# GNN message-passing kernel: placing and ordering the ring-slot table among the Pool engine's constant setup, with ScalarE as its reader

A Trainium2 kernel in raw Bass, reviewed for correctness before it was run.

## The reference

~~~python
import numpy as np
import jax
import jax.numpy as jnp
def _softmax(x, axis=-1):
    return jax.nn.softmax(x, axis=axis)
def _gelu(x):
    return jax.nn.gelu(x, approximate=True)
def _silu(x):
    return jax.nn.silu(x)
def _sigmoid(x):
    return jax.nn.sigmoid(x)
def _layernorm(x, axis=-1, eps=1e-05):
    m = jnp.mean(x, axis=axis, keepdims=True)
    v = jnp.var(x, axis=axis, keepdims=True)
    return (x - m) / jnp.sqrt(v + eps)
def _scatter_add(tgt, idx, src, axis=0):
    return tgt.at[idx].add(src)
def _segment_sum(src, seg, n):
    return jax.ops.segment_sum(src, seg, n)
kernel_name = 'mk_gnn_resnorm_d2_gnn_r8_f32ec6'
def setup_inputs(seed: int=0):
    np.random.seed(seed)
    _w = jnp.asarray
    def _rec_inputs():
        import jax
        import jax.numpy as jnp
        _gk = jax.random.key(seed)
        x = -0.0003713 + 1 * jax.random.normal(jax.random.fold_in(_gk, 1), (6250, 256), jnp.float32)
        _s = jax.random.randint(jax.random.fold_in(_gk, 2), (50000,), 0, 6250, jnp.int32)
        _d = jax.random.randint(jax.random.fold_in(_gk, 3), (50000,), 0, 6250, jnp.int32)
        _loop = jnp.arange(6250, dtype=jnp.int32)
        src = jnp.concatenate([_s, _d, _loop])
        dst = jnp.concatenate([_d, _s, _loop])
        _o = jnp.argsort(dst, stable=True)
        src = src[_o]
        dst = dst[_o]
        edge_weight1 = jax.random.uniform(jax.random.fold_in(_gk, 12), (106250, 1), jnp.float32, 0.0, 0.999998)
        return (x, src, dst, edge_weight1)
    x, src, dst, edge_weight1 = _rec_inputs()
    def _L0_gnn_setup():
        import jax, jax.numpy as jnp
        import numpy as np
        N_NODES = 6250
        DIM_H = 256
        N_EDGES = 100000
        LN_EPS = 1e-05
        def _layer_norm(x, g, b):
            mu = jnp.mean(x, axis=-1, keepdims=True)
            var = jnp.mean(jnp.square(x - mu), axis=-1, keepdims=True)
            return (x - mu) * jax.lax.rsqrt(var + LN_EPS) * g + b
        key = jax.random.key(seed)
        ks = jax.random.split(key, 12)
        d = DIM_H
        def lin(k, fan_in, fan_out):
            lim = 1.0 / np.sqrt(fan_in)
            kw, kb = jax.random.split(k)
            W = jax.random.uniform(kw, (fan_in, fan_out), jnp.float32, -lim, lim)
            b = jax.random.uniform(kb, (fan_out,), jnp.float32, -lim, lim)
            return (W, b)
        h = jax.random.normal(ks[0], (N_NODES, d), jnp.float32)
        e = jax.random.randint(ks[1], (2, N_EDGES), 0, N_NODES, jnp.int64)
        d2 = jax.random.uniform(ks[2], (N_EDGES, 1), jnp.float32)
        mW1, mb1 = lin(ks[3], 2 * d + 1, d)
        mW2, mb2 = lin(ks[4], d, d)
        ln_g = jnp.ones((d,), jnp.float32)
        ln_b = jnp.zeros((d,), jnp.float32)
        uW1, ub1 = lin(ks[5], 2 * d, d)
        uW2, ub2 = lin(ks[6], d, d)
        return {'h': h, 'e': e, 'd2': d2, 'mW1': mW1, 'mb1': mb1, 'ln_g': ln_g, 'ln_b': ln_b, 'mW2': mW2, 'mb2': mb2, 'uW1': uW1, 'ub1': ub1, 'uW2': uW2, 'ub2': ub2}
    _L0_gnn_all = _L0_gnn_setup()
    _L0_gnn_in = {k: v for k, v in _L0_gnn_all.items() if k in ('mW1', 'mb1', 'ln_g', 'ln_b', 'mW2', 'mb2', 'uW1', 'ub1', 'uW2', 'ub2')}
    del _L0_gnn_all
    def _L1_gnn_setup():
        import jax, jax.numpy as jnp
        import numpy as np
        DIM = 256
        HIDDEN = 256
        NUM_ENT = 25000
        NUM_TRI = 25000
        NUM_EDGES = 75000
        key = jax.random.key(seed)
        k1, k2, k3, k4, k5 = jax.random.split(key, 5)
        entity_emb = jax.random.normal(k1, (NUM_ENT, DIM), dtype=jnp.float32)
        src_idx = jax.random.randint(k2, (NUM_EDGES,), 0, NUM_ENT, dtype=jnp.int64)
        dst_idx = jax.random.randint(k3, (NUM_EDGES,), 0, NUM_TRI, dtype=jnp.int64)
        entity_triangle_index = jnp.stack([src_idx, dst_idx], axis=0)
        bound = 1.0 / np.sqrt(DIM)
        W = jax.random.uniform(k4, (HIDDEN, DIM), minval=-bound, maxval=bound, dtype=jnp.float32)
        b = jax.random.uniform(k5, (HIDDEN,), minval=-bound, maxval=bound, dtype=jnp.float32)
        return {'entity_emb': entity_emb, 'entity_triangle_index': entity_triangle_index, 'num_triangles': NUM_TRI, 'W': W, 'b': b}
    _L1_gnn_all = _L1_gnn_setup()
    _L1_gnn_in = {k: v for k, v in _L1_gnn_all.items() if k in ('W', 'b')}
    del _L1_gnn_all
    return {'x': x, 'src': src, 'dst': dst, 'edge_weight1': edge_weight1, 'L0_gnn_mW1': _L0_gnn_in['mW1'], 'L0_gnn_mb1': _L0_gnn_in['mb1'], 'L0_gnn_ln_g': _L0_gnn_in['ln_g'], 'L0_gnn_ln_b': _L0_gnn_in['ln_b'], 'L0_gnn_mW2': _L0_gnn_in['mW2'], 'L0_gnn_mb2': _L0_gnn_in['mb2'], 'L0_gnn_uW1': _L0_gnn_in['uW1'], 'L0_gnn_ub1': _L0_gnn_in['ub1'], 'L0_gnn_uW2': _L0_gnn_in['uW2'], 'L0_gnn_ub2': _L0_gnn_in['ub2'], 'L1_gnn_W': _L1_gnn_in['W'], 'L1_gnn_b': _L1_gnn_in['b']}
def reference(x, src, dst, edge_weight1, L0_gnn_mW1, L0_gnn_mb1, L0_gnn_ln_g, L0_gnn_ln_b, L0_gnn_mW2, L0_gnn_mb2, L0_gnn_uW1, L0_gnn_ub1, L0_gnn_uW2, L0_gnn_ub2, L1_gnn_W, L1_gnn_b):
    import jax
    import jax.numpy as jnp
    def _L0_gnn_ref(h, e, d2, mW1, mb1, ln_g, ln_b, mW2, mb2, uW1, ub1, uW2, ub2):
        import jax, jax.numpy as jnp
        import numpy as np
        N_NODES = 6250
        DIM_H = 256
        N_EDGES = 100000
        LN_EPS = 1e-05
        def _layer_norm(x, g, b):
            mu = jnp.mean(x, axis=-1, keepdims=True)
            var = jnp.mean(jnp.square(x - mu), axis=-1, keepdims=True)
            return (x - mu) * jax.lax.rsqrt(var + LN_EPS) * g + b
        ei, ej = (e[0], e[1])
        hi = h[ei]
        hj = h[ej]
        x = jnp.concatenate((hi, hj, d2), axis=-1)
        msg = jax.nn.silu(x @ mW1 + mb1)
        msg = _layer_norm(msg, ln_g, ln_b)
        msg = jax.nn.silu(msg @ mW2 + mb2)
        agg = jax.ops.segment_sum(msg, ei, num_segments=h.shape[0])
        y = jnp.concatenate((h, agg), axis=-1)
        y = jax.nn.silu(y @ uW1 + ub1) @ uW2 + ub2
        return h + y
    def _L1_gnn_ref(entity_emb, entity_triangle_index, num_triangles, W, b):
        import jax, jax.numpy as jnp
        import numpy as np
        DIM = 256
        HIDDEN = 256
        NUM_ENT = 25000
        NUM_TRI = 25000
        NUM_EDGES = 75000
        src_idx = entity_triangle_index[0]
        dst_idx = entity_triangle_index[1]
        msgs = entity_emb[src_idx]
        agg = jax.ops.segment_sum(msgs, dst_idx, num_segments=num_triangles)
        counts = jax.ops.segment_sum(jnp.ones((src_idx.shape[0],), dtype=entity_emb.dtype), dst_idx, num_segments=num_triangles)
        agg = jnp.where(counts[:, None] > 0, agg / jnp.maximum(counts, 1.0)[:, None], agg)
        tri_out = jax.nn.relu(agg @ W.T + b)
        return tri_out
    edge_index = jnp.stack([src, dst])
    x = _layernorm(x + _L0_gnn_ref(x, edge_index, edge_weight1, L0_gnn_mW1, L0_gnn_mb1, L0_gnn_ln_g, L0_gnn_ln_b, L0_gnn_mW2, L0_gnn_mb2, L0_gnn_uW1, L0_gnn_ub1, L0_gnn_uW2, L0_gnn_ub2), axis=-1)
    x = _layernorm(x + _L1_gnn_ref(x, edge_index, 6250, L1_gnn_W, L1_gnn_b), axis=-1)
    return x
_drawn_inputs = setup_inputs
def setup_inputs(seed=0):
    import zlib
    import numpy as np
    out = dict(_drawn_inputs(seed))
    spreads = {'L0_gnn_ln_g': (1.0, 0.2), 'L0_gnn_ln_b': (0.0, 0.1)}
    factors = {'edge_weight1': 43.935, 'L0_gnn_mb1': 3.034, 'L0_gnn_ub1': 8.0, 'L0_gnn_ub2': 3.058}
    for name, (base, spread) in spreads.items():
        noise = np.random.default_rng([zlib.crc32(name.encode()), seed]).standard_normal(out[name].shape)
        drawn = base * np.exp(spread * noise) if base else spread * noise
        out[name] = jnp.asarray(drawn.astype(out[name].dtype))
    for name, factor in factors.items():
        out[name] = (out[name] * factor).astype(out[name].dtype)
    return out
~~~

## The kernel before

This version failed with a data race:

~~~text
RaceCondition: Serialization hazard (Pool instruction with Q7 core 6 writing SBUF partitions 96-111 then Pool instruction with Q7 core 0 writing SBUF partitions 96-111): the earlier instruction is Pool instruction #17 and engine Pool is only synchronized with Pool instructions through #4 when the current instruction issues; two Q7 cores both reading, or both writing, the same 16 SBUF partitions at the same time can corrupt data and hang the Pool engine (seen on trn2 hardware). Make the Pool engine wait for the earlier instruction's completion before it issues the current one.
Earlier instruction:
I-599 :  PL Iota out=[dt.int32@arena_set+30720:[[44800, 128], [1, 880]]] pattern=[[1, 880]] base=0 channel_multiplier=0  update:S[s_constc]++1
Current instruction:
I-600 :  PL Iota out=[dt.int32@vtab_set+84480:[[880, 1], [1, 210]]] pattern=[[0, 14], [4, 15]] base=0 channel_multiplier=0  update:S[s_constc]++1
~~~

Parts that the change does not touch are left out, as marked.

~~~python
import concourse.bass as bass
from concourse import mybir
from contextlib import ExitStack
N = 6250
D = 256
E = 106250
P = 128
H = D // P
LN_EPS = 1e-5
QT = 4
TILES = -(-E // P)
CHUNKS = -(-TILES // P)
FULL = E // P
REST = E - FULL * P
NB = 125
BLOCKS = N // NB
QUADS = -(-(TILES + BLOCKS - 1) // QT)
VISITS = QUADS * QT
ROWS = N + NB
PAD = N
SUMROWS = 50 * P
TABLES = QT
PARTS = 3
CW = D + 1
ROUND = 1.5 * 2.0 ** 23
MAGIC = 0x5F3759DF
XSLOTS = 4
NEWTON = 3
NEWTON_OPS = 3 + 3 * NEWTON
TILE_QUADS = -(-TILES // QT)
RING = 64
RING_QUADS = RING // QT
BEHIND = BLOCKS - 1
RING0 = 60
RING0_QUADS = RING0 // QT
LAG = -(-BEHIND // QT)
assert RING - BEHIND < 4 * QT and RING0_QUADS == LAG + 2
assert BLOCKS * NB == N and SUMROWS >= N + P and REST > 0 and NB + PARTS == P and D == 256
def gnn(nc, x, src, dst, edge_w, mW1, mb1, ln_g, ln_b, mW2, mb2, uW1, ub1, uW2, ub2, W, b, out):
    f32, i32, bf16 = mybir.dt.float32, mybir.dt.int32, mybir.dt.bfloat16
    ALU = mybir.AluOpType
    ACT = mybir.ActivationFunctionType
    AX = mybir.AxisListType
    p_tab = nc.dram_tensor("p_tab", (ROWS, D), f32, kind="Internal").ap()
    rec_tab = nc.dram_tensor("rec_tab", (CHUNKS * P * P, 3), f32, kind="Internal").ap()
    x1_tab = nc.dram_tensor("x1_tab", (ROWS, D), f32, kind="Internal").ap()
    loc_tab = nc.dram_tensor("loc_tab", (1, VISITS * P), bf16, kind="Internal").ap()
    wgt_tab = nc.dram_tensor("wgt_tab", (PARTS, VISITS * P), bf16, kind="Internal").ap()
    sums = [nc.dram_tensor(f"sum_{r}", (SUMROWS, D), f32, kind="Internal").ap() for r in range(TABLES)]
    with ExitStack() as ctx:
        def sb(name, shape, dt=f32):
            return ctx.enter_context(nc.sbuf_tensor(name, shape, dt))
        def sem(name):
            return ctx.enter_context(nc.semaphore(name))
# ... lines 55 to 65 left out
        BIG_W = BLOCKS * PARTS * D // 2
        RING0_W = RING0 * D
        WORK_W = 10240
# ... lines 69 to 71 left out
        ROWS_W = BLOCKS * CW
# ... lines 73 to 76 left out
        LATE = 31000
        assert SAME1 + 2 * QT * NB <= LATE >= BIG_W
        vloc = sb("vloc", [P, VISITS])
        vtab = sb("vtab", [P, VISITS], i32)
        vblk, vslot, vslot0, tslot = (vtab[32 * i:32 * i + 1, :] for i in range(4))
        esrc = sb("esrc", [P, CHUNKS * P], i32)
        ekey = sb("ekey", [P, CHUNKS * P])
# ... lines 84 to 122 left out
        VCH = -(-VISITS // P)
# ... lines 124 to 173 left out
        W_ALL = CHUNKS * P
# ... lines 175 to 182 left out
        ps = ctx.enter_context(nc.psum_tensor("ps", [P, 8, 512], f32))
        PM, PZ, PP, PK = 0, 2, 4, 6
        def flat(ap):
            return ap.rearrange("p a b -> p (a b)")
        SPLIT = ((0, 112), (112, NB))
        GROUP = 10
        STORES = 32 * (BLOCKS // GROUP)
        NORM_ORDER = (("dve", GROUP, 0), ("act", GROUP, 2), ("dve", 2 * GROUP, 1), ("pool", GROUP, 4), ("act", 2 * GROUP, 3))
        def by_place(rows_, group):
            return rows_[group * GROUP * NB:(group + 1) * GROUP * NB, :].rearrange("(j p) d -> p j d", p=NB)
        s_const, s_constc, s_zeroed, s_pad = sem("s_const"), sem("s_constc"), sem("s_zeroed"), sem("s_pad")
        s_edges, s_weights, s_tables = sem("s_edges"), sem("s_weights"), sem("s_tables")
        s_ends, s_tile, s_prev, s_range = sem("s_ends"), sem("s_tile"), sem("s_prev"), sem("s_range")
# ... lines 196 to 212 left out
        EDGE = [["gat0", "gat1", "gat2", "gat3", "loc0", "loc1", "wgt0", "wgt1", "hott", "keyt", "apart", "same", "dup", "dif", "sidx", "qexp", "pre",
# ... lines 214 to 216 left out
        BLOCK = ["load0", "load1", "xcopy", "half", "agg", "cnt", "cols", "colev", "hmm", "hpre", "hid", "hcols", "hcolev",
# ... lines 218 to 232 left out
        AHEAD = LAG + 2
# ... lines 234 to 275 left out
        def _(sp):
# ... lines 277 to 289 left out
                              (blb[:, :], b)):
                row = row if len(row.shape) == 2 else row.rearrange("(a n) -> a n", a=1)
                sp.dma_start(dest, row.to_broadcast([P, D])).then_inc(s_weights, 16)
            for a, row in enumerate((ln_g, ln_b)):
                for h in range(H):
                    sp.dma_start(gb[:, h, a:a + 1], row[h * P:(h + 1) * P].rearrange("(p a) -> p a", a=1))\
                        .then_inc(s_weights, 16)
            sp.wait_ge(s_zeroed, 1)
            for t in sums:
                sp.dma_start(t.rearrange("(p a) d -> p a d", p=P),
                             zeros[:, :].unsqueeze(1).to_broadcast([P, SUMROWS // P, D])).then_inc(s_tables, 16)
            for t in (p_tab, x1_tab):
                sp.dma_start(t[N:ROWS, :], zeros[0:NB, :]).then_inc(s_tables, 16)
            with sp.If(tiles_down(sp) > 0):
                sp.wait_ge(f_done, 16 * W_ALL)
                sp.dma_start(f_sorted.rearrange("p (k e) -> p k e", k=CHUNKS),
                             rec_tab.rearrange("(k r e) a -> r k (e a)", r=P, e=P)).then_inc(f_load, 16)
            def pq_step(q, k):
                n = q + XSLOTS - 1
                if live(n, BLOCKS):
                    if later(n, XSLOTS):
                        sp.wait_ge(s_xt, q)
                    for a, z in SPLIT:
                        sp.dma_start(pxin[a:z, (k - 1) % XSLOTS, :], x[bass.ds(n * NB + a, z - a), :])\
                            .then_inc(s_xload[(k - 1) % XSLOTS], 16)
                if live(q - 1, BLOCKS):
                    o = (k - 1) % 2
                    sp.wait_ge(s_prow, q)
                    for a, z in SPLIT:
                        sp.dma_start(p_tab[bass.ds((q - 1) * NB + a, z - a), :], prow[a:z, o, :])\
                            .then_inc(s_pst[o], 16)
                if isinstance(q, int) and q == 0:
                    store_places()
            def store_places():
                sp.wait_ge(s_wvis, 5)
                whole = VISITS // P
                for held, row in ((locv, loc_tab[0, :]), *((wvis[:, i], wgt_tab[i, :]) for i in range(PARTS))):
                    row = row.rearrange("(v n) -> v n", n=P)
                    sp.dma_start(row[0:whole * P, :].rearrange("(c v) n -> v c n", v=P), held[:, 0:whole, :])\
                        .then_inc(s_vtab, 16)
                    sp.dma_start(row[whole * P:VISITS, :], held[0:VISITS - whole * P, whole, :]).then_inc(s_vtab, 16)
            steps(sp, BLOCKS, 1, pq_step, ahead=XSLOTS - 1, by=XSLOTS, slots=XSLOTS)
            sp.wait_ge(s_wpart, 5)
            sp.dma_start(big[NB:P, :, :, :].rearrange("p j k d -> p j (k d)"),
                         w1cp[0:PARTS, :, :].rearrange("p k d -> p (k d)").unsqueeze(1)
                         .to_broadcast([PARTS, BLOCKS, PARTS * D])).then_inc(s_wrow, 16)
            sp.wait_ge(s_vtab, 16 * 2 * (1 + PARTS))
            def place_rows(v, par):
                if later(v, 2):
                    sp.wait_ge(e[0]["qexp"], v - 1)
                sp.dma_start(lrow[0:NB, par, :], loc_tab[:, bass.ds(v * (QT * P), QT * P)].to_broadcast([NB, QT * P]))\
                    .then_inc(e[0][f"loc{par}"], 16)
                sp.dma_start(hott[NB:P, par, :, :].rearrange("p u n -> p (u n)"),
                             wgt_tab[:, bass.ds(v * (QT * P), QT * P)]).then_inc(e[0][f"wgt{par}"], 16)
            def step_0(q, k_):
                if live(q + LAG + 2, QUADS):
                    place_rows(q + LAG + 2, (k_ + LAG) % 2)
            message_loop(sp, step_0)
            sp.wait_ge(e[0]["qexp"], QUADS)
            for g in range(BLOCKS // GROUP):
                for a, z in SPLIT:
                    sp.dma_start(rows[a:z, g * GROUP:(g + 1) * GROUP, 0:D], by_place(x, g)[a:z]).then_inc(s_xrows, 16)
            sp.wait_ge(e[0]["silu"], 2 * TILE_QUADS)
            for dest, arr in ((u1, uW1), (u2, uW2)):
                sp.dma_start(dest[:, :, :], arr.rearrange("(k p) d -> p k d", p=P)).then_inc(s_late, 16)
            for dest, row in ((ub1b, ub1), (ub2b, ub2)):
                sp.dma_start(dest[:, :], row.rearrange("(a n) -> a n", a=1).to_broadcast([P, D])).then_inc(s_late, 16)
            sp.wait_ge(e[0]["added"], 16 * QT * TILE_QUADS)
            def load_0(q, par):
                if later(q, 2):
                    sp.wait_ge(k[0]["half"], q - 1)
                for r in range(TABLES):
                    sp.dma_start(blk[:, par, r, :], sums[r][bass.ds(q * NB, P), :]).then_inc(k[0][f"load{par}"], 16)
            steps(sp, BLOCKS, 0, load_0)
            def store(g, to, stored):
                for a, z in SPLIT:
                    sp.dma_start(by_place(to, g)[a:z], rows[a:z, g * GROUP:(g + 1) * GROUP, 0:D]).then_inc(stored, 16)
            for g in range(BLOCKS // GROUP):
                sp.wait_ge(k[0]["norm"], GROUP * (g + 1))
                store(g, x1_tab[0:N, :], s_x1st)
            sp.wait_ge(s_x1st, STORES)
            def load_1(q, par):
                if later(q, 2):
                    sp.wait_ge(k[1]["res"], q - 1)
                sp.dma_start(xin[:, par, :], x1_tab[bass.ds(q * NB, P), :]).then_inc(k[1][f"load{par}"], 16)
            sp.wait_ge(e[1]["acc"], QUADS * QT)
            steps(sp, BLOCKS, 0, load_1)
            for done, count, g in NORM_ORDER:
                sp.wait_ge(s_norm1[done], count)
                store(g, out, s_out)
            sp.wait_ge(s_out, STORES)
        @block.gpsimd
        def _(pool):
            nc.gpsimd.memset(loaded[:, 0:2, CHUNKS - 1, :].bitcast(i32), PAD).then_inc(s_pad, 2)
            nc.gpsimd.memset(loaded[:, 2, CHUNKS - 1, :], 0.0).then_inc(s_pad, 1)
            nc.gpsimd.memset(zeros[:, :], 0.0).then_inc(s_zeroed, 1)
            nc.gpsimd.memset(ident[:, :], 0.0).then_inc(s_constc, 1)
            nc.gpsimd.memset(lower[:, :], 1.0).then_inc(s_constc, 1)
            nc.gpsimd.memset(nextp[:, :], 0.0).then_inc(s_constc, 1)
            nc.gpsimd.memset(wrap[:, :], 0.0).then_inc(s_constc, 1)
            nc.gpsimd.memset(ones[:, :], 1.0).then_inc(s_const, 1)
            nc.gpsimd.memset(onesf[:, :], 1.0).then_inc(s_const, 1)
            nc.gpsimd.iota(trash_i[:, :], pattern=[[0, QT]], base=N, channel_multiplier=1).then_inc(s_constc, 1)
            nc.gpsimd.iota(tnum_i[:, :], pattern=[[P, CHUNKS]], base=0, channel_multiplier=1).then_inc(s_constc, 1)
            nc.gpsimd.iota(viota_i[:, :], pattern=[[1, VISITS]], base=0, channel_multiplier=0).then_inc(s_constc, 1)
            nc.gpsimd.iota(tslot[:, 0:14 * RING0_QUADS], pattern=[[0, 14], [QT, RING0_QUADS]], base=0, channel_multiplier=0)\
                .then_inc(s_constc, 1)
            pool.wait_ge(s_constc, 8)
            for mat, op, fill, base in ((ident, ALU.not_equal, 1.0, 0), (lower, ALU.is_gt, 0.0, 0),
                                        (nextp, ALU.not_equal, 1.0, 1)):
                nc.gpsimd.affine_select(out=mat[:, :], in_=mat[:, :], compare_op=op, fill=fill, base=base,
                                        pattern=[[-1, P]], channel_multiplier=1).then_inc(s_const, 1)
            nc.gpsimd.affine_select(out=wrap[:, :], in_=wrap[:, :], compare_op=ALU.not_equal, fill=1.0, base=1 - P,
                                    pattern=[[P, P]], channel_multiplier=1).then_inc(s_const, 1)
            nc.gpsimd.tensor_copy(trash[:, :], trash_i[:, :]).then_inc(s_const, 1)
            nc.gpsimd.tensor_copy(tnum[:, :], tnum_i[:, :]).then_inc(s_const, 1)
            pool.wait_ge(s_const, 8)
            nc.gpsimd.tensor_copy(identh[:, :], ident[:, :]).then_inc(s_const, 1)
            nc.gpsimd.tensor_copy(nodes[:, :], viota_i[:, 0:NB]).then_inc(s_const, 1)
            with pool.If(tiles_down(pool) > 0):
                pool.wait_ge(f_ready, 5)
                def place(c):
                    nc.gpsimd.tensor_copy(f_slot_i[:, :], f_pos_i[:, bass.ds(c, 1)]).then_inc(f_copied, 1)
                    nc.gpsimd.tensor_copy(f_slot[:, :], f_rec[:, bass.ds(c, 1), :].rearrange("p a d -> p (a d)"))\
                        .then_inc(f_copied, 1)
                    pool.wait_ge(f_copied, 2 * (c + 1))
                    pool.sem_inc(s_turn_pool, 1)
                    pool.indirect_dma_start(
                        out=rec_tab[:, :], out_offset=bass.IndirectOffsetOnAxis(ap=f_slot_i[:, 0:1], axis=0),
                        in_=f_slot[:, :], in_offset=None).then_inc(f_done, 16)
                place(0)
                with pool.Fori(1, W_ALL) as c:
                    pool.wait_ge(f_done, 16 * c)
                    pool.sem_inc(s_turn_pool, 1)
                    place(c)
            pool.wait_ge(s_tables, 16 * (TABLES + 2))
            for par in (0, 1):
                pool.wait_ge(s_pst[par], 32 * BLOCKS // 2)
            pool.wait_ge(s_vtab, 16 * 2 * (1 + PARTS))
            pool.wait_ge(s_esrc, 4)
            pool.wait_ge(s_bias, 6)
            pool.wait_ge(s_q3, BLOCKS)
            pool.wait_ge(s_wrow, 16)
            def gather_0(g):
                if g >= RING0_QUADS:
                    pool.wait_ge(e[0]["silu"], 2 * (g - RING0_QUADS + 1))
                for u in range(QT):
                    tile = g * QT + u
                    pool.indirect_dma_start(
                        out=ring0[:, tile % RING0, :], out_offset=None, in_=p_tab[:, :],
                        in_offset=bass.IndirectOffsetOnAxis(ap=esrc[:, tile:tile + 1], axis=0))\
                        .then_inc(e[0][f"gat{g % 4}"], 16)
            def add(q, par):
                pool.wait_ge(e[0]["tot"], q + 1)
                pool.wait_ge(e[0]["sidx"], q + 1)
                if q >= 1:
                    pool.wait_ge(e[0]["added"], q * (16 * QT))
                for u in range(QT):
                    pool.indirect_dma_start(
                        out=sums[u][:, :], in_=tot[:, par, u, :], in_offset=None,
                        out_offset=bass.IndirectOffsetOnAxis(ap=sidx[:, par, u:u + 1], axis=0),
                        compute_op=ALU.add).then_inc(e[0]["added"], 16)
            for q in range(-LAG - 1, TILE_QUADS + 2):
                if q + LAG + 1 < TILE_QUADS:
                    gather_0(q + LAG + 1)
                if q >= 2:
                    add(q - 2, q % 2)
            pool.wait_ge(s_xrows, STORES)
            def copy_x(q, par):
                if later(q, 2):
                    pool.wait_ge(k[0]["cols"], q - 1)
                    pool.sem_inc(s_turn_pool, 1)
                nc.gpsimd.tensor_copy(xin[0:NB, par, :], rows[0:NB, bass.ds(q, 1), 0:D]
                                      .rearrange("p a d -> p (a d)")).then_inc(k[0]["xcopy"], 1)
            steps(pool, BLOCKS, 0, copy_x)
            pool.wait_ge(s_x1st, STORES)
            pool.wait_ge(s_tables, 16 * (TABLES + 2))
            pool.wait_ge(s_esrc, 1)
            for tile in range(TILE_QUADS * QT):
                if tile >= RING - BEHIND:
                    pool.wait_ge(e[1]["agg"], tile - (RING - BEHIND) + 1)
                pool.indirect_dma_start(
                    out=ring[:, tile % RING, 0:D], out_offset=None, in_=x1_tab[:, :],
                    in_offset=bass.IndirectOffsetOnAxis(ap=esrc[:, tile:tile + 1], axis=0))\
                    .then_inc(s_ring[tile // QT % 4], 16)
            def add_bias(q, par):
                pool.wait_ge(s_mean, q + 1)
                if later(q, 2):
                    pool.wait_ge(k[1]["res"], q - 1)
                    pool.sem_inc(s_turn_pool, 1)
                nc.gpsimd.tensor_tensor(hpre2[0:NB, par, :], hpre[0:NB, par, :], blb[0:NB, :], ALU.add)\
                    .then_inc(s_biased, 1)
            steps(pool, BLOCKS, 0, add_bias, by=4)
            pool.wait_ge(s_shift, 1)
            for q in range(4 * GROUP, 5 * GROUP):
                nc.gpsimd.tensor_scalar(rows[0:NB, q, 0:D], rows[0:NB, q, 0:D], momb[:, 1, q:q + 1],
                                        nwb[:, 3, q:q + 1], ALU.subtract, ALU.mult).then_inc(s_norm1["pool"], 1)
        @block.tensor
        def _(pe):
            pe.wait_ge(s_const, 10)
            pe.wait_ge(s_weights, 16 * 11)
            for kd in range(H):
                for kh in range(H):
                    last = nc.tensor.transpose(ps[:, PK, (kd * H + kh) * P:(kd * H + kh + 1) * P],
                                               wl[:, kh, kd * P:(kd + 1) * P], ident[:, :])
            last.then_inc(s_wtr, 1)
            pe.wait_ge(s_wt, 1)
            def tile_before(tile, prev):
                pe.wait_ge(tile, 4)
                nc.tensor.matmul(ps[:, PK, 0:CHUNKS], nextp[:, :], thi[:, 3, :], start=True, stop=False)
                nc.tensor.matmul(ps[:, PK, 1:CHUNKS], wrap[:, :], thi[:, 3, 0:CHUNKS - 1], start=False, stop=True)\
                    .then_inc(prev, 1)
            tile_before(s_tile, s_prev)
            pe.wait_ge(s_down, 2)
            nc.tensor.matmul(ps[:, PP, 0:1], onesf[:, :], down[:, CHUNKS:CHUNKS + 1], start=True, stop=True)\
                .then_inc(s_down, 1)
            with pe.If(tiles_down(pe) > 0):
                def counts(q):
                    pe.wait_ge(f_count, q + 1)
                    nc.tensor.matmul(ps[:, PZ, 0:1], lower[:, :], f_cum[0][:, W_ALL - 1:W_ALL], start=True, stop=True)
                    nc.tensor.matmul(ps[:, PZ, 1:2], onesf[:, :], f_cum[0][:, W_ALL - 1:W_ALL], start=True, stop=True)\
                        .then_inc(f_based, 1)
                with pe.Fori(0, BLOCKS + 1) as q:
                    counts(q)
                tile_before(f_tile, f_prev)
            HV = VISITS // 2
# ... lines 516 to 703 left out
                if later(q, 2):
                    pe.wait_ge(t["colev"], q - 1)
                for c in range(H):
                    last = nc.tensor.transpose(ps[:, PZ + par, c * P:c * P + NB],
                                               rows[0:NB, q, c * P:(c + 1) * P], ident[0:NB, 0:NB])
                last.then_inc(t["cols"], 1)
            def project(q, par):
                pe.wait_ge(t["colev"], q + 1)
                if later(q, 2):
                    pe.wait_ge(s_mean, q - 1)
                for c in range(H):
                    last = nc.tensor.matmul(ps[0:NB, PM + par, 0:D], col[:, par, c, 0:NB], wt[:, c, :],
                                            start=c == 0, stop=c == H - 1)
                last.then_inc(t["omm"], 1)
            def block_1(q, par):
                if live(q, BLOCKS):
                    columns_1(q, par)
                if live(q - 1, BLOCKS):
                    project(q - 1, 1 - par)
            pe.wait_ge(e[1]["acc"], QUADS * QT)
            for q in range(BLOCKS + 1):
                block_1(q, q % 2)
        @block.scalar
        def _(ac):
            ac.wait_ge(s_wtr, 1)
            nc.scalar.activation(flat(wt[:, :, :]), ps[:, PK, :], ACT.Copy).then_inc(s_wt, 1)
            def pq_step(q, par):
                if live(q, BLOCKS):
                    ac.wait_ge(s_xt, q + 1)
                    if later(q, 2):
                        ac.wait_ge(s_pqmm, q - 1)
                    nc.scalar.activation(pcol[:, par, :, 0:NB],
                                         ps[:, PZ + par, 0:H * P].rearrange("p (h n) -> p h n", h=H)[:, :, 0:NB],
                                         ACT.Copy).then_inc(s_xtev, 1)
                if live(q - 1, BLOCKS):
                    ac.wait_ge(s_prow, q)
                    ac.sem_inc(s_turn_act, 1)
                    nc.scalar.activation(big[0:NB, bass.ds(q - 1, 1), 0, :].rearrange("p a d -> p (a d)"),
                                         ps[0:NB, PM + 1 - par, D:2 * D], ACT.Copy).then_inc(s_q1, 1)
                if live(q - 2, BLOCKS):
                    ac.wait_ge(s_qr, q - 1)
                    ac.sem_inc(s_turn_act, 1)
                    nc.scalar.activation(big[0:NB, bass.ds(q - 2, 1), 1, :].rearrange("p a d -> p (a d)"),
                                         qres[:, par, :], ACT.Copy).then_inc(s_q2, 1)
            steps(ac, BLOCKS, 2, pq_step, by=4)
            s = e[0]
            slot_reg = ac.alloc_register("act_slot")
            def slots(q):
                ac.load([slot_reg], tslot[:, bass.ds(q, 1)])
                return ring0[:, bass.ds(ac.snap(slot_reg, min_val=0, max_val=RING0 - QT), QT), :]
            def silu(q, par, v, rows_):
                if v == 0:
                    ac.wait_ge(s["pre"], QT * (q + LAG + 1) if not isinstance(q, int) else QT * min(q + LAG + 1, QUADS))
                    if later(q, 2):
                        ac.wait_ge(s["ztr"], 2 * (q - 1))
                    ac.sem_inc(s_turn_act, 1)
                nc.scalar.activation(act[:, par, 2 * v:2 * v + 2, :], rows_[:, 2 * v:2 * v + 2, :], ACT.Silu)\
                    .then_inc(s["silu"], 1)
            def compare(q, par):
                ac.wait_ge(s["keyt"], q + 1)
                if later(q, 2):
                    ac.wait_ge(s["ded"], q - 1)
                    ac.wait_ge(s["dup"], QT * (q - 1))
                for u in range(QT):
                    nc.scalar.activation(same[:, par, u, :], ps[:, PK, u * P:(u + 1) * P], ACT.Square,
                                         bias=key[:, par, u:u + 1], scale=-1.0).then_inc(s["apart"], 1)
                ac.wait_ge(s["apart"], QT * (q + 1))
                nc.scalar.activation(same[:, par, :, :], same[:, par, :, :], ACT.Relu, bias=onesf[:, 0:1], scale=-1.0)\
                    .then_inc(s["same"], 1)
            def norm_columns(q, par, h):
                ac.wait_ge(s["ztr"], 2 * q + h + 1)
                if h == 0 and later(q, 2):
                    ac.wait_ge(s["mm"], q - 1)
                nc.scalar.activation(zt[:, par, h, :], ps[:, PZ + h, :], ACT.Identity,
                                     bias=gb[:, h, 1:2], scale=gb[:, h, 0:1]).then_inc(s["zev"], 1)
            def message(q, par):
                ac.wait_ge(s["mm"], q + 1)
                if later(q, 2):
                    ac.wait_ge(s["ded"], q - 1)
                nc.scalar.activation(msg[:, par, :, 0:D],
                                     ps[:, PM:PM + 2, :].rearrange("p b (u d) -> p (b u) d", u=2), ACT.Silu)\
                    .then_inc(s["msg"], 1)
            def total(q, par):
                ac.wait_ge(s["ded"], q + 1)
                if later(q, 2):
                    ac.wait_ge(s["added"], (q - 1) * (16 * QT))
                nc.scalar.activation(tot[:, par, :, :],
                                     ps[:, PM:PM + 2, :].rearrange("p b (u d) -> p (b u) d", u=2), ACT.Copy)\
                    .then_inc(s["tot"], 1)
            def step_0(q, k_):
                par = k_ % 2
                if live(q, TILE_QUADS):
                    rows_ = slots(q)
                for i in range(2):
                    if live(q, TILE_QUADS):
                        silu(q, par, i, rows_)
                    if live(q - 1, TILE_QUADS):
                        norm_columns(q - 1, 1 - par, i)
                if live(q - 2, TILE_QUADS):
                    total(q - 2, par)
                if live(q, TILE_QUADS):
                    compare(q, par)
                if live(q - 1, TILE_QUADS):
                    message(q - 1, 1 - par)
            ac.wait_ge(s_weights, 16 * 11)
            message_loop(ac, step_0)
            t = k[0]
            def block_0(q, par):
                if live(q, BLOCKS):
                    ac.wait_ge(t["cols"], q + 1)
                    if later(q, 2):
                        ac.wait_ge(t["hmm"], q - 1)
                    nc.scalar.activation(col[:, par, :, 0:NB],
                                         ps[:, PZ + par, :].rearrange("p (h n) -> p h n", n=P)[:, :, 0:NB],
                                         ACT.Copy).then_inc(t["colev"], 1)
                if live(q - 2, BLOCKS):
                    ac.wait_ge(t["hpre"], q - 1)
                    if later(q - 2, 2):
                        ac.wait_ge(t["hcols"], q - 3)
                    nc.scalar.activation(hid[0:NB, par, :], hpre[0:NB, par, :], ACT.Silu).then_inc(t["hid"], 1)
                if live(q - 3, BLOCKS):
                    o = 1 - par
                    ac.wait_ge(t["hcols"], q - 2)
                    if later(q - 3, 2):
                        ac.wait_ge(t["omm"], q - 4)
                    nc.scalar.activation(hcol[:, o, :, 0:NB],
                                         ps[:, PP + o, 0:H * P].rearrange("p (h n) -> p h n", n=P)[:, :, 0:NB],
                                         ACT.Copy).then_inc(t["hcolev"], 1)
            steps(ac, BLOCKS, 3, block_0, by=4)
            t = k[1]
            def block_1(q, par):
                if live(q, BLOCKS):
                    ac.wait_ge(t["cols"], q + 1)
                    if later(q, 2):
                        ac.wait_ge(t["omm"], q - 1)
                    nc.scalar.activation(col[:, par, 0:H, 0:NB],
                                         ps[:, PZ + par, 0:H * P].rearrange("p (h n) -> p h n", h=H)[:, :, 0:NB],
                                         ACT.Copy).then_inc(t["colev"], 1)
                if live(q - 1, BLOCKS):
                    o = 1 - par
                    ac.wait_ge(t["omm"], q)
                    if later(q - 1, 2):
                        ac.wait_ge(s_biased, q - 2)
                    ac.sem_inc(s_turn_act, 1)
                    nc.scalar.activation(hpre[0:NB, o, :], ps[0:NB, PM + o, 0:D], ACT.Identity,
                                         scale=cnt[:, 1, bass.ds(q - 1, 1)]).then_inc(s_mean, 1)
            ac.wait_ge(t["cnt"], 2)
            steps(ac, BLOCKS, 1, block_1, by=4)
            ac.wait_ge(s_shift, 2)
            for g in (2, 3):
                for q in range(g * GROUP, (g + 1) * GROUP):
                    nc.scalar.activation(rows[0:NB, q, 0:D], rows[0:NB, q, 0:D], ACT.Identity,
                                         bias=shiftb[:, q:q + 1], scale=nwb[:, 3, q:q + 1]).then_inc(s_norm1["act"], 1)
        @block.vector
        def _(dve):
            def split(first, rest, parts, sem_, at):
                left = [first, *rest]
                nc.vector.tensor_copy(parts[0], first).then_inc(sem_, 1)
                for i in range(PARTS - 1):
                    dve.wait_ge(sem_, at + 2 * i + 1)
                    nc.vector.tensor_tensor(left[i + 1], left[i], parts[i], ALU.subtract).then_inc(sem_, 1)
                    dve.wait_ge(sem_, at + 2 * i + 2)
                    nc.vector.tensor_copy(parts[i + 1], left[i + 1]).then_inc(sem_, 1)
            dve.wait_ge(s_edges, 16 * 9)
            nc.vector.tensor_copy(ends[:, :, :, :], loaded[:, 0:2].bitcast(i32)).then_inc(s_ends, 1)
            dve.wait_ge(s_ends, 1)
            dve.wait_ge(s_const, 10)
            def find_ranges(sems_, at):
                ends_, tile, prev, range_ = sems_
                nc.vector.tensor_reduce(out=thi[:, 0, :], in_=ends[:, 1], axis=AX.X, op=ALU.min).then_inc(tile, 1)
                nc.vector.tensor_reduce(out=thi[:, 1, :], in_=ends[:, 1], axis=AX.X, op=ALU.max).then_inc(tile, 1)
                dve.wait_ge(tile, 2)
                nc.vector.tensor_scalar(thi[:, 0:2, :], thi[:, 0:2, :], 1.0 / NB, (NB - 1) / (2.0 * NB),
                                        ALU.mult, ALU.subtract).then_inc(tile, 1)
                dve.wait_ge(tile, 3)
                nc.vector.tensor_scalar(thi[:, 0:2, :], thi[:, 0:2, :], ROUND, None, ALU.add).then_inc(ends_, 1)
                dve.wait_ge(ends_, at + 1)
                nc.vector.tensor_scalar(thi[:, 2:4, :], thi[:, 0:2, :], ROUND, float(BLOCKS - 1), ALU.subtract, ALU.min)\
                    .then_inc(tile, 1)
                dve.wait_ge(tile, 4)
                nc.vector.scalar_tensor_tensor(out=next_v[:, :], in0=thi[:, 3, :], scalar=1.0, in1=tnum[:, :],
                                               op0=ALU.add, op1=ALU.add).then_inc(range_, 1)
                dve.wait_ge(prev, 1)
                nc.vector.tensor_tensor(first_v[:, :], ps[:, PK, 0:CHUNKS], tnum[:, :], ALU.add).then_inc(range_, 1)
                dve.wait_ge(range_, 2)
            nc.vector.tensor_copy(viota[:, :], viota_i[:, :]).then_inc(s_ends, 1)
            find_ranges((s_ends, s_tile, s_prev, s_range), 2)
            nc.vector.tensor_tensor(down[:, 0:CHUNKS], ps[:, PK, 0:CHUNKS], thi[:, 2, :], ALU.is_gt).then_inc(s_down, 1)
            dve.wait_ge(s_down, 1)
            nc.vector.tensor_reduce(out=down[:, CHUNKS:CHUNKS + 1], in_=down[:, 0:CHUNKS], axis=AX.X, op=ALU.add)\
                .then_inc(s_down, 1)
            dve.wait_ge(s_down, 3)
            nc.vector.tensor_copy(down_i[:, :], ps[:, PP, 0:1]).then_inc(s_flag, 1)
            with dve.If(tiles_down(dve) > 0):
                flat_dst = ends[:, 1].rearrange("p k e -> p (k e)")
                nc.vector.tensor_scalar(f_blk, flat_dst, 1.0 / NB, (NB - 1) / (2.0 * NB), ALU.mult, ALU.subtract)\
                    .then_inc(f_back, 1)
                dve.wait_ge(f_back, 1)
                nc.vector.tensor_scalar(f_blk, f_blk, ROUND, None, ALU.add).then_inc(f_back, 1)
                dve.wait_ge(f_back, 2)
                nc.vector.tensor_scalar(f_blk, f_blk, ROUND, None, ALU.subtract).then_inc(f_back, 1)
                nc.vector.memset(f_run[:, :], 0.0).then_inc(f_back, 1)
                nc.vector.memset(f_pos, 0.0).then_inc(f_back, 1)
                for a, whole in enumerate((ends[:, 0], ends[:, 1], loaded[:, 2])):
                    nc.vector.tensor_copy(f_rec[:, :, a], whole.rearrange("p k e -> p (k e)")).then_inc(f_ready, 1)
                dve.wait_ge(f_back, 5)
                shifts = [1 << i for i in range(W_ALL.bit_length())]
                assert len(shifts) % 2 == 0 and shifts[-1] < W_ALL
                SEQ = 1 + 2 * len(shifts) + 5
                def block_places(q):
                    n = [0]
# ... lines 915 to 942 left out
            HV = VISITS // 2
# ... lines 944 to 1263 left out
_INS = ["x", "src", "dst", "edge_weight1", "L0_gnn_mW1", "L0_gnn_mb1", "L0_gnn_ln_g", "L0_gnn_ln_b", "L0_gnn_mW2",
        "L0_gnn_mb2", "L0_gnn_uW1", "L0_gnn_ub1", "L0_gnn_uW2", "L0_gnn_ub2", "L1_gnn_W", "L1_gnn_b"]
def kernel(**inputs):
# ... lines 1267 to 1272 left out
    for name in _INS:
        a = _np.ascontiguousarray(inputs[name])
        arrays[f"in_{name}_dram"] = a
        args.append(nc.dram_tensor(f"in_{name}_dram", a.shape, _mybir.dt.from_np(a.dtype), kind="ExternalInput").ap())
    args.append(nc.dram_tensor("out_0_dram", (N, D), _mybir.dt.float32, kind="ExternalOutput").ap())
# ... lines 1278 to 1281 left out
~~~

## The change

The Pool engine builds the constant tables and, on partition 96 of `vtab`, the row `tslot`, which gives ScalarE the ring slot of each tile quad. The one-partition iota now runs after all the 128-partition constants have finished, behind `pool.wait_ge(s_const, 10)`, so that no two Q7 cores work on partitions 96-111 together. The earlier constant wait drops to seven increments. ScalarE waits for the eighth increment of `s_constc` before its message loop reads the table.

~~~diff
--- before.py
+++ after.py
@@ -391,11 +391,9 @@
             nc.gpsimd.memset(onesf[:, :], 1.0).then_inc(s_const, 1)
             nc.gpsimd.iota(trash_i[:, :], pattern=[[0, QT]], base=N, channel_multiplier=1).then_inc(s_constc, 1)
             nc.gpsimd.iota(tnum_i[:, :], pattern=[[P, CHUNKS]], base=0, channel_multiplier=1).then_inc(s_constc, 1)
             nc.gpsimd.iota(viota_i[:, :], pattern=[[1, VISITS]], base=0, channel_multiplier=0).then_inc(s_constc, 1)
-            nc.gpsimd.iota(tslot[:, 0:14 * RING0_QUADS], pattern=[[0, 14], [QT, RING0_QUADS]], base=0, channel_multiplier=0)\
-                .then_inc(s_constc, 1)
-            pool.wait_ge(s_constc, 8)
+            pool.wait_ge(s_constc, 7)
             for mat, op, fill, base in ((ident, ALU.not_equal, 1.0, 0), (lower, ALU.is_gt, 0.0, 0),
                                         (nextp, ALU.not_equal, 1.0, 1)):
                 nc.gpsimd.affine_select(out=mat[:, :], in_=mat[:, :], compare_op=op, fill=fill, base=base,
                                         pattern=[[-1, P]], channel_multiplier=1).then_inc(s_const, 1)
@@ -405,8 +403,11 @@
             nc.gpsimd.tensor_copy(tnum[:, :], tnum_i[:, :]).then_inc(s_const, 1)
             pool.wait_ge(s_const, 8)
             nc.gpsimd.tensor_copy(identh[:, :], ident[:, :]).then_inc(s_const, 1)
             nc.gpsimd.tensor_copy(nodes[:, :], viota_i[:, 0:NB]).then_inc(s_const, 1)
+            pool.wait_ge(s_const, 10)
+            nc.gpsimd.iota(tslot[:, 0:14 * RING0_QUADS], pattern=[[0, 14], [QT, RING0_QUADS]], base=0, channel_multiplier=0)\
+                .then_inc(s_constc, 1)
             with pool.If(tiles_down(pool) > 0):
                 pool.wait_ge(f_ready, 5)
                 def place(c):
                     nc.gpsimd.tensor_copy(f_slot_i[:, :], f_pos_i[:, bass.ds(c, 1)]).then_inc(f_copied, 1)
@@ -805,8 +806,9 @@
                     compare(q, par)
                 if live(q - 1, TILE_QUADS):
                     message(q - 1, 1 - par)
             ac.wait_ge(s_weights, 16 * 11)
+            ac.wait_ge(s_constc, 8)
             message_loop(ac, step_0)
             t = k[0]
             def block_0(q, par):
                 if live(q, BLOCKS):
~~~

## The check

The check is the build for the chip, then a run in the instruction-level simulator with its race detector on. The run must end, and the outputs must be finite and agree with the reference within bounds. The ways it can end:

A. it passes
B. a data race: two accesses to the same memory (SBUF, PSUM or DRAM) that nothing orders, a PSUM bank conflict among them
C. a semaphore race: a wait that different increments can meet, or an increment or clear that is not ordered with a wait and can change what the wait sees
D. deadlock or hang: instructions wait on each other for ever, whether the build finds the cycle, the simulator stops, or the run times out
E. NaN or inf turns up in an output or on the way
F. wrong values: finite, but they differ from the reference by more than the check allows
G. a read of memory that was never written or still holds another tile's data, or an access out of bounds
H. the build refuses the kernel: no space, an operand or instruction that the hardware rules do not allow, or a check of the builder such as low-precision accumulation
I. the chip stops the program with an error

## The review, before the run

**The reported hazard.** The `tslot` iota covers only partition 96, yet the tool message assigns its write to Q7 core 0. Core 6 writes the same 16 partitions in every full-height Pool instruction. The Trainium skill's GPSIMD Engine Reference says consecutive Pool instructions are no barrier between cores, so a completion wait is needed.

The new line is `pool.wait_ge(s_const, 10)`. The visible increments of `s_const` are:
- `ones` and `onesf`: 2
- three `affine_select` in the loop: 5
- `wrap`: 6
- `trash` and `tnum`: 8
- `identh` and `nodes`: 10

All come from Pool, and the tenth belongs to the Pool instruction just before the iota. The message counts Pool's progress as a prefix ("through #4"), so this wait also covers the memsets on `s_pad` and `s_zeroed` and the iotas on `s_constc`.

**`s_constc` counts.** Four memsets (`ident`, `lower`, `nextp`, `wrap`) and three iotas (`trash_i`, `tnum_i`, `viota_i`) give 7, matching `pool.wait_ge(s_constc, 7)`. The eighth increment is issued after that wait in Pool's own order, so it cannot meet it early. ScalarE's `ac.wait_ge(s_constc, 8)` needs every increment. Pool reaches the iota using only its own semaphores, so neither wait can close a cycle.

**Iota against later Pool writes.** No direct Pool wait follows the iota.
- In the `If` body, `place(0)` copies over all partitions after `f_ready` only. That is a latent hazard, but `setup_inputs` sorts `dst`, so `tiles_down` is zero and the branch is skipped.
- The next Pool instructions are indirect DMAs. Their index reads are not a second core writing through the lanes.
- The next compute write is `copy_x`. Before it, `gather_0` has waited on `e[0]["silu"]` for g >= 15. ScalarE produces `silu` after its wait for `s_constc` 8, so the iota is ordered through ScalarE.

**Table contents.** `14 * RING0_QUADS` is 210 entries. TILES is 831, so TILE_QUADS is 208 and the index stays in range. Values run 0 to 56, which equals `RING0 - QT`. The row does not overlap `vblk`, `vslot` or `vslot0`, which sit on partitions 0, 32 and 64. The output is int32 and is read into a register.

**Ring reuse.** Gather g waits for both `silu` increments of quad g-15, the previous owner of its 4 slots. `silu(q)` waits for `pre` of 4(q+14), covering visits through 4q+55. The last visit of tile 4q+3 is at most 4q+52, so all additions precede the read. At q=207 the bound is capped by `min(q + LAG + 1, QUADS)` for integer q. A register-valued q of 207 would ask for 884 against 880, so that trip must be peeled by `message_loop`, which is not shown.

**Pool and ScalarE progress.** `gather_0(q+14)` needs `silu(q-1)`. `add(q-2)` needs `tot` from ScalarE step q, whose `silu` needs gathers through q+13 at most, issued one Pool step earlier. There is no cycle.

**Accumulation semaphore.** `add` waits for all earlier `added` increments before issuing. ScalarE's wait on `(q - 1) * (16 * QT)` therefore cannot be filled by a newer DMA.

**Least trusted place.** The first 15 gather quads are issued with no wait in `gather_0` and share four semaphores, so quads 0, 4, 8 and 12 all raise `gat0`. The skill's DMA page warns that in-flight transfers sharing a semaphore can meet each other's waits. From g=15 on, the `silu` chain implies gathers through g-2 have landed, so the risk is confined to the start and depends on the unshown consumer. The layer-1 ring guards this point with `RING - BEHIND < 4 * QT`, which suggests the consumer accounts for it.

The earlier run stopped in the constant setup, so the message loop, layer 1 and numerics of this version have not been exercised. The build had already succeeded, and the edit adds no new instruction form. Nothing in the edit touches numerics, and the PSUM ordering visible on ScalarE is unchanged.

Chances: A 60%, B 14%, C 7%, D 7%, E 1%, F 6%, G 3%, H 1%, I 1%.

Forecast: A

## The result

The version failed with a semaphore race.

~~~text
SemaphoreRace: DVE (I-18459) waits for semaphore $168 e0_gat0 >= 64, which can be met by Pool (I-686) (incremented it to 16), Pool (I-689) (incremented it to 32), Pool (I-692) (incremented it to 48), Pool (I-695) (incremented it to 64) and also by Pool (I-692) (incremented it to 48), Pool (I-695) (incremented it to 64), Pool (I-734) (incremented it to 80), Pool (I-737) (incremented it to 96): on hardware the wait may pass after either.
~~~

## The repair

A later version passed the same check. Against the failing version:

~~~diff
--- before.py
+++ after.py
@@ -426,18 +426,20 @@
             pool.wait_ge(s_tables, 16 * (TABLES + 2))
             for par in (0, 1):
                 pool.wait_ge(s_pst[par], 32 * BLOCKS // 2)
             pool.wait_ge(s_vtab, 16 * 2 * (1 + PARTS))
             pool.wait_ge(s_esrc, 4)
             pool.wait_ge(s_bias, 6)
             pool.wait_ge(s_q3, BLOCKS)
             pool.wait_ge(s_wrow, 16)
             def gather_0(g):
+                if g >= 4:
+                    pool.wait_ge(e[0]["pre"], QT * (g - 3))
                 if g >= RING0_QUADS:
                     pool.wait_ge(e[0]["silu"], 2 * (g - RING0_QUADS + 1))
                 for u in range(QT):
                     tile = g * QT + u
                     pool.indirect_dma_start(
                         out=ring0[:, tile % RING0, :], out_offset=None, in_=p_tab[:, :],
                         in_offset=bass.IndirectOffsetOnAxis(ap=esrc[:, tile:tile + 1], axis=0))\
                         .then_inc(e[0][f"gat{g % 4}"], 16)
             def add(q, par):
~~~

## Why

The fault is in `gather_0`, which the change did not touch. It issues four gathers per quad, each with `.then_inc(e[0][f"gat{g % 4}"], 16)`. Its only throttle is `if g >= RING0_QUADS:`. With BLOCKS = 50, BEHIND is 49, LAG is 13 and RING0_QUADS is 15.

The Pool loop runs `for q in range(-LAG - 1, TILE_QUADS + 2)` and gathers quad q + 14. Quads 0 to 14 go out for q = -14 to 0. `add` starts only at q = 2, so no wait stands between these 60 gathers. Four semaphores serve 15 quads: quads 0, 4, 8 and 12 all raise `gat0`, which can climb to 256 before Pool waits for any consumer.

One quad is 4 × 16 = 64 increments, the threshold in `e0_gat0 >= 64`. The tool's first set, I-686, I-689, I-692 and I-695, lies three numbers apart. At that spacing the sixteen gathers of quads 0 to 3 span 48 numbers, so quad 4 begins at 686 + 48 = 734. I-734 and I-737 are therefore quad 4's first two gathers.

The second set is the last two gathers of quad 0 plus the first two of quad 4, again 64 increments. Nothing orders the increments of these gathers among themselves, so the wait may pass while tiles 0 and 1 of quad 0 have not landed.

The repair adds to `gather_0`:

`if g >= 4:`
`    pool.wait_ge(e[0]["pre"], QT * (g - 3))`

Quad 4 now waits for `pre` >= 4, and quad g for `pre` of all visit quads up to g - 4. If `pre` rises only after DVE has waited for the matching gather, quad g - 4 has landed and its wait is past before quad g raises the same semaphore. At most four quads are then open, one per semaphore. Four DMAs of one quad may share a semaphore, because the reader asks for all 64.

This cures the fault by adding the missing order, and both added lines belong to it. They matter only for g = 4 to 14. From g = 15 the existing `silu` wait covers quad g - 15, and `silu(g - 15)` waited for `pre` of 4(g - 1), which is more than 4(g - 3). The cost is a shallower run-up: at the start Pool may run four quads ahead instead of fifteen.

The `tslot` move, the counts 7, 8 and 10 and the ScalarE wait have nothing to do with this fault. The repair leaves them as they are and that version passed. The earlier version stopped in the constant setup, so the shortage of semaphores came to light only once that was fixed.

The evidence does not settle which DVE line I-18459 comes from, nor where `pre` is incremented; both lie in the left-out part. That `pre` follows the `gat` wait is inferred from how `silu` uses it and from the passing run. The other three `gat` semaphores have the same shape in the code, but only `gat0` was reported.

## On a chip

It could do harm: DVE could use slots of `ring0` whose gather has not fully landed, giving wrong values and no error. The Trainium skill's page DMA: Bandwidth & Descriptors says that two in-flight DMAs sharing a semaphore can satisfy each other's wait, and records partitions read stale on trn2. This kernel was not run on a chip, so how often it would happen is not shown.

## The review in hindsight

The review found the spot and the mechanism. Under "Least trusted place" it wrote that the first 15 quads "share four semaphores, so quads 0, 4, 8 and 12 all raise `gat0`", and it cited the rule about shared semaphores. It still gave C 7% and forecast A.

The step that went wrong was "The layer-1 ring guards this point with `RING - BEHIND < 4 * QT`, which suggests the consumer accounts for it." A guard on `ring` was taken as evidence about `ring0`. That half of the assertion bounds the layer-1 run-ahead at 64 - 49 = 15 tiles, below the 16 that four semaphores cover. The half for layer 0, `RING0_QUADS == LAG + 2`, says nothing about the semaphores, and the same comparison there is 60 tiles against 16.

Leaving the risk to "the unshown consumer" was true as far as it went, but gave the likely consumer too much credit. One that waits for its own quad's 64 cannot tell quad 0's increments from quad 4's; it would have had to wait for the whole run-up at once. Otherwise the cure had to be an order on the producer or more semaphores, and the printed `gather_0` has no wait before g = 15.

Its finding that from g = 15 the `silu` chain bounds the gathers agrees with the arithmetic.

## What to carry to other kernels

For every prefetch loop, count the groups the producer can issue before its first wait on a consumer, and compare that with the number of semaphores they rotate over. More DMA groups than semaphores, where the issuer does not wait for the earlier group's completion either, means a later group can meet a wait that counts only up to an earlier group, even if the data slots never overlap. Check the run-up trips separately, since a slot-reuse wait may begin only after the ring is full. When two rings look alike, work out the bound for each one, and after one race is fixed look for others in the code the earlier run never reached.
